# A change to a kernel

A Trainium2 kernel in raw Bass. Each change is traced through the code before it is run; then its result is given, and at the end why.

## The inputs

From the reference program:

~~~python
kernel_name = 'mk_decoder_preln_d2_seqx_r8_c795b5'
~~~

The reference program's inputs, by name, type and shape:

~~~text
x: float32 [4, 256, 256]
ctx_512: float32 [4, 512, 64]
L0_attn_q1_w: float32 [256, 256]
L0_attn_k1_w: float32 [256, 256]
L0_attn_q2_w: float32 [256, 256]
L0_attn_k2_w: float32 [256, 256]
L0_attn_v_w: float32 [256, 256]
L0_attn_o_w: float32 [256, 256]
L0_attn_lambda_param: float32 [16]
L0_xattn_Wq: float32 [2048, 256]
L0_xattn_w_kc_q: float32 [16, 128, 192]
L0_xattn_w_kc_kv: float32 [16, 128, 64]
L0_xattn_W_qr: float32 [16, 192, 64]
L0_xattn_W_kr: float32 [16, 64, 64]
L0_xattn_Wo: float32 [256, 2048]
L0_ffn_gate_weight: float32 [64, 256]
L0_ffn_inv_mapping: int32 [8, 8]
L0_ffn_mask_up_W: float32 [8, 256, 8]
L0_ffn_gate_W: float32 [8, 176, 256]
L0_ffn_gate_qa: float32 [8, 8, 8, 256]
L0_ffn_gate_qb: float32 [8, 8, 176, 8]
L0_ffn_gate_scale: float32 [8, 176]
L0_ffn_up_W: float32 [8, 176, 256]
L0_ffn_up_qa: float32 [8, 8, 8, 256]
L0_ffn_up_qb: float32 [8, 8, 176, 8]
L0_ffn_up_scale: float32 [8, 176]
L0_ffn_down_W: float32 [8, 256, 176]
L0_ffn_down_qa: float32 [8, 8, 8, 176]
L0_ffn_down_qb: float32 [8, 8, 256, 8]
L0_ffn_down_scale: float32 [8, 256]
L0_ffn_sh_gate_W: float32 [352, 256]
L0_ffn_sh_up_W: float32 [352, 256]
L0_ffn_sh_down_W: float32 [256, 352]
L1_attn_W_in: float32 [1024, 256]
L1_attn_conv_w: float32 [512, 1, 4]
L1_attn_conv_b: float32 [512]
L1_attn_W_out: float32 [256, 512]
L1_attn_W_mlp1: float32 [1024, 256]
L1_attn_W_mlp2: float32 [256, 1024]
L1_xattn_Wq: float32 [2048, 256]
L1_xattn_w_kc_q: float32 [16, 128, 192]
L1_xattn_w_kc_kv: float32 [16, 128, 64]
L1_xattn_W_qr: float32 [16, 192, 64]
L1_xattn_W_kr: float32 [16, 64, 64]
L1_xattn_Wo: float32 [256, 2048]
L1_ffn_w_gate: float32 [704, 256]
L1_ffn_w_up: float32 [704, 256]
L1_ffn_w_down: float32 [256, 704]
L1_ffn_up_reorder_index: int32 [256]
L1_ffn_down_reorder_index: int32 [704]
~~~

## The kernel

This version passes the check below. Parts that the changes do not touch are left out, as marked.

~~~python
from contextlib import ExitStack
import concourse.bass as bass
from concourse import mybir
P = 128
NB, S, D = 4, 256, 256
T = NB * S
TB = S // P
NT = T // P
KD = D // P
H = 16
HD = D // H
LC = 512
LT = LC // P
DC, DCQ, R, KH = 64, 192, 64, 128
QH = DCQ // 2
EPS = 1e-5
DI, TAPS, MLP = 512, 4, 1024
XPAD = S + TAPS - 1
FI = 704
FC = (FI + P - 1) // P
FH = FI // 2
# ... lines 22 to 26 left out
NX, NE, MK, MR, MI, TOPK = 64, 8, 8, 8, 176, 6
# ... lines 28 to 37 left out
PLACE = {e: i for i, e in enumerate(ORDER)}
# ... lines 39 to 56 left out
    n = 1
    for d in dims:
        n *= d
    ap = region[base:base + rows, start:start + n // 2].bitcast(dt)
    names = ["a", "b", "c", "d"][:len(dims)]
    if len(dims) > 1:
        ap = ap.rearrange(f"p ({' '.join(names)}) -> p {' '.join(names)}",
                          **dict(zip(names[1:], dims[1:])))
    return ap
def schedule():
    ev = []
    add = lambda *e: ev.append(e)
    n = NB * H
    def folds(layer, c, part):
        if part == 0:
            add("fold_n", layer, c)
        elif part == 1 and layer == 0:
            add("fold_l", c)
        elif part == 2 and layer == 0:
            add("fold_z", c)
        elif part in (1, 2):
            add("fold_y", c, part - 1)
# ... lines 79 to 89 stand in the diff
        if 3 <= i < n + 3:
            add("a_turn", i - 3)
        if i < n:
            add("a_exp", i)
        if 2 <= i <= n + 1:
            add("a_mix", i - 2)
        if 1 <= i <= n:
            add("a_inverse", i - 1)
            add("a_scale", i - 1)
        if i >= 7 and (i - 7) % 4 == 0:
            add("a_heads", (i - 7) // 4)
# ... lines 101 to 109 stand in the diff
                add("a_v", b + 1)
        if i < n and i % 4 < 2 and i // 4 + 1 < n // 4:
            add(("a_q", "a_k")[i % 4], i // 4 + 1)
        if i < NB:
            add("rope", i)
        if i < n and at in FOLDS_AT:
            folds(0, b, FOLDS_AT.index(at))
    forward = {}
    def tokens(b, first):
        steps = [(k, ("f_quant", b, k)) for k in range(3)] + [(3, ("f_xt", b)), (4, ("f_sel", b))]
        for t in range(TB):
            m = TB * b + t
            steps += [(5 + 4 * t + k, e) for k, e in (
                (0, ("f_g", m, 0)), (0, ("f_g", m, 1)), (1, ("f_u", m, 0)), (1, ("f_u", m, 1)), (1, ("f_silu", m)),
                (2, ("f_product", m)), (3, ("f_scale", m)), (4, ("f_rescale", m)), (5, ("f_exponent", m)),
                (6, ("f_sum", m)), (7, ("f_round", m)), (8, ("f_t", m)), (9, ("f_y", m)), (10, ("f_add", m)))]
# ... lines 126 to 132 stand in the diff
            b, g = divmod(p, H // 2)
            if L == 0:
                add("x_q", b, g)
            else:
                add("r_g", b, g, 0)
                if p >= 1:
                    add("r_q", *divmod(p - 1, H // 2))
                add("r_g", b, g, 1)
        ahead = AHEAD[L]
        add("xt", "BE"[L], 0)
# ... lines 143 to 149 stand in the diff
                add("x_scores", L, i)
            if 3 <= i < n + 3:
                add("x_turn", L, i - 3, 0)
                add("x_turn", L, i - 3, 1)
            if i < n:
                add("x_exp", L, i)
            if 1 <= i <= n:
                add("x_norm", L, i - 1)
            if i >= 6 and i % 2 == 0 and i - 6 < n:
                add("x_heads", L, (i - 6) // 2)
            p = i // 2 + ahead
            b, g = divmod(p, H // 2)
            if L == 0 and i % 2 == 1 and p < n // 2:
                add("x_q", b, g)
            if L == 1 and i % 2 == 1 and p <= n // 2:
                if p < n // 2:
                    add("r_g", b, g, 0)
                add("r_q", *divmod(p - 1, H // 2))
            if L == 1 and i % 2 == 0 and ahead < p <= n // 2:
                add("r_g", *divmod(p - 1, H // 2), 1)
            if i >= 21 and (i - 21) % H == 0:
                add("x_out", L, (i - 21) // H, 0)
# ... lines 172 to 177 stand in the diff
                for e in gating((i - 22) // H).get((i - 22) % H, ()):
                    add(*e)
            if L == 1:
# ... lines 181 to 187 stand in the diff
    shared = [("m_sg", 0), ("m_su", 0), ("m_sg", 1), ("m_su", 1), ("m_sy", 0), ("m_sg", 2), ("m_su", 2), ("m_sy", 1),
              ("m_sg", 3), ("m_su", 3), ("m_sy", 2), ("m_sy", 3)]
    after = {1: last[0:1], 2: last[1:2], 3: last[2:4], 5: last[4:5], 6: last[5:7], 9: last[7:8]}
    for k, e in enumerate(shared):
        add(*e)
# ... lines 193 to 203 stand in the diff
    for what, first in ((0, 0), (1, 2), (2, 4), (3, 11)):
        for c in range(FC):
            prepare[first + c // 3].append(("w_fetch", what, c))
    rest = [("w_dmax",), ("w_dall",)] + [("w_quant", 2, p) for p in range(4)]
    for k, e in enumerate(rest):
        prepare[5 + k].append(e)
    for a in range(2):
        rest = [("w_quant", a, p) for p in range(6)] + [("w_turn", a), ("w_gather", a, 0), ("w_gather", a, 1),
                                                        ("w_row", a)]
        for k, e in enumerate(rest):
            prepare[11 + 10 * a + k].append(e)
    for i in range(len(m) + 5):
        if i < len(m):
            if m[i][1] == 0:
                add("m_wx", m[i][0])
            add("m_xe", *m[i])
        if 1 <= i <= len(m):
            add("m_a", *m[i - 1])
        if 2 <= i <= len(m) + 1:
            add("m_g", *m[i - 2])
        if i >= 4 and i % 2 == 0 and i - 4 < len(m):
            add("m_a2", *m[i - 4])
# ... lines 226 to 245 stand in the diff
        else:
            add(*e)
    latent(1)
# ... lines 249 to 255 stand in the diff
    return ev
PE_STEPS = {"xt", "a_q", "a_k", "a_v", "a_scores", "a_turn", "a_heads", "a_out",
            "kv_turn", "fold_n", "fold_l", "fold_z", "fold_y", "fold_u",
            "m_gate", "m_wdt", "m_flat", "m_wt", "m_sg", "m_su", "m_sy", "m_wx", "m_xe", "m_a", "m_g", "m_a2",
            "m_y", "d_x", "d_z", "d_out", "d_m1", "d_m2",
            "w_count", "w_turn", "w_gather", "w_row", "f_xt", "f_sel", "f_g", "f_u", "f_t", "f_y",
            "x_q", "x_scores", "x_turn", "x_heads", "x_out", "r_g", "r_q"}
WIDE, TURN, HEADS, QUERIES, ANY = (0, 2), (2, 2), (4, 1), (5, 1), (6, 4)
RINGS = {n: ring for ring, names in (
    (WIDE, ("a_scores", "x_scores", "fold_y", "w_turn", "w_gather", "w_row")),
    (HEADS, ("a_heads", "x_heads")),
    (QUERIES, ("a_q", "a_k", "x_q", "r_g"))) for n in names}
SLOTS = 10
def area(s):
    if s < 2:
        return s, 0
    if s < 6:
        return s // 2 + 1, 512 * (s % 2)
    return s - 6, 0
def decoder(nc, d, out):
    steps = schedule()
    slot_of, use_of = {}, {}
    used = {ring: 0 for ring in (WIDE, TURN, HEADS, QUERIES, ANY)}
    switch = {}
    last, attention = [{}, {}], True
    for e in steps:
        if e[0] in PE_STEPS:
            if e in (("m_sg", 0), ("xt", "E", 0)):
                attention = e[0] == "xt"
                switch[e] = list(last[attention].values())
            if e[0] == "f_xt" and e[1] == NB - 1:
                attention = False
                switch[e] = list(last[attention].values())
            ring = RINGS.get(e[0], TURN) if attention else ANY
            first, size = ring
            slot_of[e], use_of[e] = first + used[ring] % size, used[ring] // size
# ... lines 292 to 297 stand in the diff
            return ctx.enter_context(nc.sbuf_tensor(name, shape, dt))
        def sem(name):
            return ctx.enter_context(nc.semaphore(name))
        X = sb("X", [P, NT, D])
        XN = sb("XN", [P, NT, D])
        XT = sb("XT", [P, KD, T])
        ident = sb("ident", [P, P])
        work = sb("work", [P, 20 * 1024])
        stats = sb("stats", [P, 2, TB, 6])
        mv = sb("mv", [P, 2, TB, 2])
        rstd = sb("rstd", [P, 2, 2, TB])
        neg_half = sb("neg_half", [P, TB])
        psum = [ctx.enter_context(nc.psum_tensor(f"banks{2 * s}_{2 * s + 1}", [P, 1024], F32)) for s in range(4)]
        def view(e, *dims, rows=P, base=0):
            tensor, start = area(slot_of[e])
            return carve(psum[tensor], start, *dims, rows=rows, base=base)
        def halfwords(e, *dims):
            tensor, start = area(slot_of[e])
            return carve_as(psum[tensor], start, BF16, *dims)
        o = 0
        a_wq = carve(work, o, KD, 4, P); o += 1024
        a_wk = carve(work, o, KD, 4, P); o += 1024
# ... lines 320 to 332 left out
        fold = sb("fold", [P, 10 * 1024])
        Z = carve(fold, 0, KD, H * DC)
        Y = carve(fold, 0, KD, H // 2, 3, P)
        N = carve(fold, KD * H * DCQ, H, 2, DC)
        U = carve(fold, KD * H * DCQ + H * 2 * DC, H // 2, D)
# ... lines 338 to 345 left out
        kv = carve(fold, 2048, NB * LT, DC)
        kv_m = carve(fold, 3072, NB * LT, DC)
        k_cos = carve(fold, 4096, LT, DC)
        k_sin = carve(fold, 4352, LT, DC)
        L = carve(fold, 5632, 4, DC)
        expert = carve(staged[:, :, :].rearrange("p a b -> p (a b)"), 0, EXPERTS, EXPERT)
        m_mu = carve(fold, KD * H * DCQ, NE, P)
        m_WX = carve(fold, 0, 3, T)
        m_sgw = carve(fold, 2048, KD, 3 * P)
        m_suw = carve(fold, 2816, KD, 3 * P)
        m_sdw = carve(fold, 3584, 3, D)
        m_pick = carve(fold, 4352, NE, P)
        m_gw = carve(fold, 5376, KD, NX)
        m_sel = carve(fold, 5504, NX, rows=NX)
# ... lines 360 to 364 left out
        w_Q = carve_as(fold, 8192, BF16, FC, D)
        w_QT = carve_as(fold, 8960, BF16, KD, FI)
        w_urow = carve(fold, 7168, D).bitcast(I32)
        w_iota = carve(fold, 7424, D)
# ... lines 369 to 394 left out
        f_T = [carve(work, at, FI) for at in (16896, 17600, 18304)]
        f_E = [carve(work, at, FI) for at in (19008, 19712, 14848)]
        f_s = sb("f_s", [P, 2, 3, NT])
        d_win = carve(work, 13312, KD, 2 * DI)
        d_wout = carve(work, 15360, DI // P, D)
        d_w1 = carve(work, 16384, KD, MLP)
        d_w2 = carve(work, 18432, MLP // P, D)
        d_conv = sb("d_conv", [P, DI // P, TAPS])
        d_bias = sb("d_bias", [P, DI // P])
        o = 0
        d_N = carve(work, o, 2 * TB, D); o += 1024
        d_XP = carve(work, o, 2, DI // P, XPAD); o += 2 * DI // P * XPAD
        d_C = carve(work, o, 2, DI // P, S)
        d_Z = [carve(side, 1408, DI // P, S), carve(work, 9792, DI // P, S)]
# ... lines 409 to 423 left out
        m_mx = carve(work, o, NT, NE); o += 64
        m_sum = carve(work, o, NT, NE); o += 64
        m_rsum = carve(work, o, NT, NE); o += 64
# ... lines 427 to 436 left out
        m_scal = carve(work, o, NT, NE); o += 64
# ... lines 438 to 450 left out
        dve_step = sem("dve_step")
# ... lines 452 to 458 left out
        norm_rstd = sem("norm_rstd")
        normed = sem("normed")
# ... lines 461 to 469 left out
        d_conv_ready = sem("d_conv_ready")
# ... lines 471 to 494 left out
        expert_loaded = [sem(f"expert_loaded{f}") for f in range(NE)]
# ... lines 496 to 509 left out
        def full(eng, e):
            eng.wait_ge(slot_full[slot_of[e]], use_of[e] + 1)
# ... lines 512 to 515 left out
        def kv_keys(b, half, t):
            return x_KT[DC * half:DC * half + DC, b % 2, :].rearrange("p (c t k) -> p c t k", t=2, k=P)[:, :, t, :]
# ... lines 518 to 520 left out
        def kv_slot(e, half):
            return view(e, LT // 2, P)[DC * half:DC * half + DC]
# ... lines 523 to 530 left out
        def _(sp):
# ... lines 532 to 562 left out
            for f in range(NE):
# ... lines 564 to 574 left out
            sp.dma_start(d_conv[:, :, :], d["d_conv"]).then_inc(d_loaded, 16)
            sp.dma_start(d_bias[:, :], d["d_bias"]).then_inc(d_loaded, 16)
            full(sp, ("m_y", NE - 1, NB - 1))
            for c in range(4):
# ... lines 579 to 581 left out
                if c == 3:
                    full(sp, ("d_out", NB - 1))
# ... lines 584 to 591 left out
        def _(pool):
# ... lines 593 to 596 left out
            def norm(e):
                _, kind, b = e
                n = norm_no[(kind, b)]
                pool.wait_ge(norm_stats, n + 1)
                if kind in "GH":
                    ins = pool.tensor_scalar(rstd[:, n % 2, 0, :], mv[:, n % 2, :, 1], 1e-24, 1.0 / D,
                                             ALU.max, ALU.mult)
                else:
                    ins = pool.tensor_scalar(rstd[:, n % 2, 0, :], mv[:, n % 2, :, 1], EPS, None, ALU.add)
# ... lines 606 to 608 left out
                pool.tensor_tensor(rstd[:, n % 2, 1, :], rstd[:, n % 2, 0, :], neg_half[:, :], ALU.pow)\
                    .then_inc(norm_rstd, 1)
# ... lines 611 to 634 left out
            def w_fetch(e):
# ... lines 636 to 642 left out
                elif what == 1:
# ... lines 644 to 663 left out
                    taken(pool, ("f_u", n, x))
                pool.wait_ge(f_silu, n + 1)
                pool.tensor_tensor(f_T[n % 3], f_T[n % 3], f_SG[:, n % 2, :], ALU.mult).then_inc(f_product, 1)
            def f_sum(e):
                n = e[1]
                pool.wait_ge(f_exponents, n + 1)
                pool.tensor_tensor(f_T[n % 3], f_T[n % 3], f_E[n % 3], ALU.add).then_inc(f_summed, 1)
            def f_add(e):
                n = e[1]
                taken(pool, ("f_y", n))
                pool.tensor_tensor(X[:, n, :], X[:, n, :], f_Y[:, n % 2, :], ALU.add).then_inc(x_done, 1)
            def a_scale(e):
                i = e[1]
                pool.wait_ge(a_inverted, i + 1)
                if i >= 4:
                    full(pool, ("a_turn", i - 4))
                pool.tensor_tensor(a_A[:, i % 4], a_P[:, i % 3, :, 0, :],
                                   by_map(a_r, i)[:, :, 0].unsqueeze(2).to_broadcast([P, 2, S]), ALU.mult)\
                    .then_inc(a_scaled, 1)
            tail = {"rope": rope, "a_scale": a_scale, "w_start": w_start, "w_fetch": w_fetch, "w_dall": w_dall, "f_product": f_product_, "f_sum": f_sum, "f_add": f_add}
            for e in steps:
                if e[0] == "norm":
# ... lines 686 to 692 stand in the diff
                if e[0] == "r_g":
                    r, c = e[2] % 2, rotated(e[3])
                    taken(pool, e)
                    pool.tensor_tensor(r_R[:, r, c], r_R[:, r, c], r_M[:, r, c], ALU.add).then_inc(r_ready, 1)
                if e[0] == "m_gate" and e[1] == 0:
                    for f in range(EXPERTS):
                        scale_expert(f)
                if e[0] == "m_y" and e[2] == NB - 1 and e[1] + EXPERTS < NE:
                    scale_expert(e[1] + EXPERTS)
        @block.scalar
        def _(act):
            act.dma_start(ident[:, :], d["ident"]).then_inc(consts_loaded, 16)
            act.dma_start(qmask[:, :], d["qmask"]).then_inc(consts_loaded, 16)
            act.dma_start(neg_lambda[:, :], d["a_lambda"].partition_broadcast(P)).then_inc(consts_loaded, 16)
            def xt(e):
                b = e[2]
                full(act, e)
                free(act.activation(XT[:, :, b * S:(b + 1) * S], view(e, KD, S), ACT.Copy), e)
            def a_q(e):
                full(act, e)
                if e[1] == 0:
                    act.wait_ge(consts_loaded, 48)
                for m in range(2):
                    ins = act.activation(a_QM[:, e[1] % 2, m, :], view(e, S), ACT.Copy, scale=qmask[:, m:m + 1])
                free(ins, e)
            def a_v(e):
# ... lines 719 to 721 left out
                for t in range(TB):
                    dst = a_V[:, b % 2, t, :].rearrange("p (h c) -> p h c", c=32)[:, :, 0:HD]
                    src = view(e, TB, H, HD)[:, t]
                    ins = act.activation(dst, src, ACT.Copy)
                free(ins, e)
            def a_exp(e):
                i = e[1]
                scores = ("a_scores", i)
# ... lines 730 to 747 left out
            def kv_turn(e):
                _, lay, b = e
                full(act, e)
                for t in range(2):
                    for half in range(2):
                        ins = act.activation(kv_keys(b, half, t), kv_slot(e, t), ACT.Copy)
# ... lines 754 to 772 left out
            def m_gate(e):
# ... lines 774 to 793 left out
            def m_wt(e):
                b = e[1]
                full(act, e)
                for half in range(2):
                    ins = act.activation(m_WT[NX * half:NX * half + NX, b * S:(b + 1) * S], view(e, S, rows=NX),
# ... lines 799 to 815 left out
            def d_x(e):
# ... lines 817 to 821 left out
                if b >= 2:
                    act.wait_ge(d_conv_ready, DI // P * (b - 1))
                free(act.activation(d_XP[:, b % 2, :, TAPS - 1:XPAD], view(e, DI // P, S), ACT.Copy), e)
            def d_z(e):
# ... lines 826 to 829 left out
                free(act.activation(d_Z[b % 2], view(e, DI // P, S), ACT.Silu), e)
            def d_silu(e):
                b = e[1]
                act.wait_ge(d_conv_ready, DI // P * (b + 1))
                for c in range(DI // P):
                    ins = act.activation(d_C[:, b % 2, c, :], d_C[:, b % 2, c, :], ACT.Silu, bias=d_bias[:, c:c + 1])
                ins.then_inc(d_silu_ready, 1)
            def d_m1(e):
                _, b, half = e
                full(act, e)
                free(act.activation(d_M[:, b % 2, 4 * half:4 * half + 4, :], view(e, 4, S), ACT.Relu), e)
# ... lines 841 to 845 left out
            def fold_y(e):
# ... lines 847 to 849 left out
                for h in range(2):
                    src = view(e, 2, 512)[:, h, 0:KD * DCQ].rearrange("p (k q) -> p k q", k=KD)
                    act.activation(Y[:, :, g, 2 * h, :], src[:, :, 0:P], ACT.Copy)
                    for x in range(2):
                        at = 64 * x + 32 * h
                        ins = act.activation(Y[:, :, g, 1, at:at + 32], src[:, :, P + 32 * x:P + 32 * x + 32],
                                             ACT.Copy)
                free(ins, e)
            def w_turn(e):
                full(act, e)
                src = halfwords(e, KD, FC * P)[:, :, 0:FI]
                free(act.activation(w_QT, src, ACT.Copy), e)
            def w_gather(e):
                _, a, k = e
                full(act, e)
                src = view(e, 2, 512)[:, :, 0:FH]
                free(act.activation(w_in[a][:, k, :].rearrange("p (a b) -> p a b", a=2), src, ACT.Copy), e)
            def f_xt(e):
                full(act, e)
                src = halfwords(e, KD, S)
                free(act.activation(f_XT[:, e[1] % 2], src, ACT.Copy), e)
# ... lines 871 to 877 left out
            def f_rescale(e):
                n = e[1]
                act.wait_ge(f_inverse, n + 1)
                act.activation(f_T[n % 3], f_T[n % 3], ACT.Copy, scale=f_s[:, 1, 2, n:n + 1]).then_inc(f_scaled, 1)
            def x_norm(e):
                _, lay, i = e
                if lay == 1:
                    act.wait_ge(x_inverted, i + 1)
                    for a in range(2):
                        ins = act.activation(x_P[:, i % 3, a, :], x_P[:, i % 3, a, :], ACT.Copy,
                                             scale=x_r[:, i % 4, a:a + 1])
                    ins.then_inc(x_norm_ready, 1)
            def f_t(e):
                n = e[1]
                full(act, e)
                src = halfwords(e, FC, P)
                act.activation(f_TT[:, n % 2, 0:FC - 1, :], src[:, 0:FC - 1, :], ACT.Copy)
                free(act.activation(f_TT[0:FI - (FC - 1) * P, n % 2, FC - 1, :],
                                    src[0:FI - (FC - 1) * P, FC - 1, :], ACT.Copy), e)
            todo = {"xt": xt, "a_q": a_q, "a_v": a_v, "a_exp": a_exp, "a_turn": a_turn,
# ... lines 898 to 901 left out
                    "fold_u": copy_to(lambda e: U[:, 2 * e[2]:2 * e[2] + 2, :], 2, D),
                    "m_gate": m_gate, "m_flat": m_flat, "m_su": m_su, "m_wx": m_wx, "m_g": m_g,
                    "d_x": d_x, "d_z": d_z, "d_silu": d_silu, "d_m1": d_m1, "fold_y": fold_y,
                    "w_turn": w_turn, "w_gather": w_gather,
                    "w_row": copy_to(lambda e: w_rows[e[1]], FI),
                    "f_xt": f_xt, "f_sel": copy_to(lambda e: f_XS[:, e[1] % 2], KD, S),
                    "f_silu": f_silu_, "f_rescale": f_rescale, "f_t": f_t, "x_norm": x_norm,
                    "m_wdt": copy_to(lambda e: m_wdT[:, e[1] * S:(e[1] + 1) * S], S, rows=NX),
                    "m_wt": m_wt,
                    "x_exp": x_exp, "x_turn": x_turn}
            for e in steps:
                if e[0] in todo:
                    todo[e[0]](e)
        @block.vector
        def _(dve):
            chain, tap = [0], {}
            def link(ins):
                chain[0] += 1
                ins.then_inc(dve_step, 1)
                dve.wait_ge(dve_step, chain[0])
            def norm(e):
# ... lines 923 to 928 stand in the diff
                                                       op1=ALU.mult, accum_out=mv[:, n % 2, t, 1:2])
                        if t == TB - 1:
# ... lines 931 to 944 stand in the diff
                for t in range(TB):
# ... lines 946 to 952 stand in the diff
                        .then_inc(normed, 1)
            def a_k(e):
                full(dve, e)
                free(dve.tensor_copy(a_KT[:, e[1] % 2, :], view(e, S)), e)
            def a_heads(e):
                full(dve, e)
                free(dve.tensor_copy(a_OT[:, e[1] % 4, :], view(e, S)), e)
            def x_out(e):
                _, lay, b, t = e
                full(dve, e)
                x = X[:, TB * b + t, :]
                free(dve.tensor_tensor(x, view(e, D), x, ALU.add), e)
                taken(dve, e)
            def a_scores(e):
                i = e[1]
                full(dve, e)
                dve.tensor_reduce(a_nm[:, i % 4, :], view(e, 4, S), AX.X, ALU.max, negate=True)\
                    .then_inc(a_max_ready, 1)
            def a_inverse(e):
                i = e[1]
                h = i // 2 * 2 % H
# ... lines 974 to 976 left out
                taken(dve, ("a_scores", i))
# ... lines 978 to 980 left out
            def a_mix(e):
# ... lines 982 to 1015 left out
            def m_gate(e):
# ... lines 1017 to 1024 left out
            def m_top(e):
                _, b, t = e
                ts, n = slice(TB * b, TB * b + TB), TB * b + t
                if t == 0:
                    taken(dve, ("m_gate", b))
# ... lines 1030 to 1042 left out
            def spread(ap, b):
                return per_group(ap, b).unsqueeze(2).to_broadcast([P, TB * NE, MK])
# ... lines 1045 to 1100 left out
                                       ALU.mult), e)
            def m_a2(e):
                full(dve, e)
                for j in range(2):
                    i = PLACE[e[1:]] + j
                    f, b = ORDER[i]
                    rows = slice(64 * j, 64 * j + 64)
                    ins = dve.tensor_tensor(m_H[64:P, i % 4, 1, :], view(e, S)[rows],
                                            m_WX[rows, f % 3, b * S:(b + 1) * S], ALU.mult)
                free(ins, e)
            def m_y(e):
                _, f, b = e
                full(dve, e)
                for t in range(TB):
                    n = TB * b + t
                    ins = dve.scalar_tensor_tensor(out=X[:, n, :], in0=view(e, TB, D)[:, t],
                                                   scalar=m_scal[:, n, f:f + 1], in1=X[:, n, :],
                                                   op0=ALU.mult, op1=ALU.add)
                free(ins, e)
                taken(dve, e)
            def d_x(e):
                b = e[1]
# ... lines 1123 to 1148 stand in the diff
                n = XN[:, TB * b:TB * b + TB, :]
                free(dve.tensor_tensor(n, view(e, TB, D), n, ALU.add), e)
                taken(dve, e)
            def d_m2(e):
                b = e[1]
                xb = X[:, TB * b:TB * b + TB, :]
                link(dve.tensor_tensor(xb, xb, XN[:, TB * b:TB * b + TB, :], ALU.add))
                residual(e)
            def r_g(e):
                _, b, g, a = e
                j = H // 2 * b + g
                full(dve, e)
                if j == 0 and a == 0:
                    dve.wait_ge(r_tables, 32)
                if j >= 2 and a == 0:
                    full(dve, ("r_q", *divmod(j - 2, H // 2)))
                    dve.wait_ge(r_ready, 2 * (j - 1))
                c, q = rotated(a), view(e, 2 - a, S)
                dve.tensor_tensor(r_R[:, j % 2, c, :], q, r_cos[:, 0:2 - a, :], ALU.mult)
                for half in range(2):
                    to, of = slice(64 * half, 64 * half + 64), slice(64 - 64 * half, P - 64 * half)
                    ins = dve.tensor_tensor(r_M[to, j % 2, c, :], q[of], r_sin[to, 0:2 - a, :], ALU.mult)
# ... lines 1171 to 1201 left out
            def w_scaled(a, part):
# ... lines 1203 to 1209 left out
                elif part == 0:
# ... lines 1211 to 1215 left out
                elif part == 1:
# ... lines 1217 to 1225 left out
            def w_quant(e):
# ... lines 1227 to 1231 left out
                elif part == first:
                    exponents(w, w_tmp)
                elif part == first + 1:
# ... lines 1235 to 1238 left out
            def f_quant(e):
                _, b, part = e
                v = f_X[:, b % 2]
                if part == 0:
                    dve.wait_ge(normed, TB * (norm_no[("F", b)] + 1))
                    link(dve.tensor_tensor(v, XN[:, TB * b:TB * b + TB, :],
# ... lines 1245 to 1248 left out
                elif part == 1:
# ... lines 1250 to 1258 left out
            def dequantise(e, a, dst):
                _, n, x = e
                at = slice(x * FH, x * FH + FH)
                full(dve, e)
                free(dve.scalar_tensor_tensor(out=dst[:, at], in0=view(e, FH), scalar=f_s[:, 0, 1, n:n + 1],
                                              in1=w_rows[a][:, at], op0=ALU.mult, op1=ALU.mult), e)
# ... lines 1265 to 1280 left out
            def f_exponent(e):
                n = e[1]
                dve.wait_ge(f_scaled, n + 1)
                link(dve.tensor_scalar(f_E[n % 3].bitcast(I32), f_T[n % 3].bitcast(I32), EXPONENT, None,
                                       ALU.bitwise_and))
                dve.tensor_scalar(f_E[n % 3], f_E[n % 3], FP8_NORMAL, FP8_ROUND, ALU.max, ALU.mult)\
                    .then_inc(f_exponents, 1)
            def f_round(e):
                n = e[1]
                dve.wait_ge(f_summed, n + 1)
                if n >= 2:
                    full(dve, ("f_t", n - 2))
                dve.tensor_tensor(f_TQ[:, n % 2, :], f_T[n % 3], f_E[n % 3], ALU.subtract).then_inc(f_rounded, 1)
            def f_y(e):
                n = e[1]
                full(dve, e)
                if n >= 2:
                    dve.wait_ge(x_done, n - 1)
                free(dve.scalar_tensor_tensor(out=f_Y[:, n % 2, :], in0=view(e, D), scalar=f_s[:, 1, 1, n:n + 1],
                                              in1=w_drow, op0=ALU.mult, op1=ALU.mult), e)
            todo = {"w_count": w_count, "w_dmax": w_dmax, "w_quant": w_quant, "f_quant": f_quant, "f_g": f_g,
                    "f_u": f_u, "f_scale": f_scale, "f_exponent": f_exponent, "f_round": f_round, "f_y": f_y,
# ... lines 1303 to 1309 stand in the diff
                if e[0] in todo:
                    todo[e[0]](e)
        @block.tensor
        def _(pe):
            def group(o, pairs):
                for n, (l, r) in enumerate(pairs):
                    ins = pe.matmul(o, l, r, start=(n == 0), stop=(n == len(pairs) - 1))
                return ins
            def xt(e):
                _, kind, b = e
                if xt_no[(kind, b)] == 0:
                    pe.wait_ge(consts_loaded, 48)
                pe.wait_ge(normed, TB * (norm_no[(kind, b)] + 1))
                o = view(e, KD, TB, P)
# ... lines 1324 to 1330 stand in the diff
                return ins
            def batch(b):
                return XT[:, :, b * S:(b + 1) * S]
            def a_in(w):
                def f(e):
                    b, g = divmod(e[1], 4)
                    if e[1] == 0:
                        pe.wait_ge(*((aq_weights, 16) if e[0] == "a_q" else (a_weights, 48)))
                        taken(pe, ("xt", "A", 0))
                    elif g == 0:
                        taken(pe, ("xt", "A", b))
                    return group(view(e, S), [(w[:, k, g, :], batch(b)[:, k]) for k in range(KD)])
                return f
            def a_v(e):
                b = e[1]
                for t in range(TB):
                    ins = group(view(e, TB, D)[:, t], [(batch(b)[:, k, t * P:(t + 1) * P], a_wv[:, k, :])
                                                       for k in range(KD)])
                return ins
            def a_scores(e):
                i = e[1]
                p, t = divmod(i, 2)
                n = i // 4
                if i % 4 == 0:
                    taken(pe, ("a_q", n))
                    taken(pe, ("a_k", n))
# ... lines 1357 to 1371 left out
            def a_heads(e):
# ... lines 1373 to 1383 left out
            def a_out(e):
                b = e[1]
                for g in range(4):
                    taken(pe, ("a_heads", 4 * b + g))
# ... lines 1388 to 1435 left out
            def x_q(e):
# ... lines 1437 to 1439 left out
                taken(pe, ("xt", "B", b))
# ... lines 1441 to 1480 left out
            def m_gate(e):
                b = e[1]
                taken(pe, ("xt", "C", b))
# ... lines 1484 to 1524 left out
            def part(f, at, *dims, **kw):
                return carve(expert[:, f % EXPERTS, :], at, *dims, **kw)
            def m_wx(e):
# ... lines 1528 to 1531 left out
                for half in range(2):
                    rows = slice(NX * half, NX * half + NX)
                    ins = pe.matmul(view(e, 2, 512)[:, half], m_pick[rows, f, :],
                                    m_WT[rows, 512 * half:512 * half + 512], start=True, stop=True)
# ... lines 1536 to 1564 left out
            def m_a2(e):
# ... lines 1566 to 1568 left out
                for c, n in enumerate((P, ML)):
                    for j, (f, b) in enumerate(pair):
# ... lines 1571 to 1583 left out
            def wide_in(w, at):
                def f(e):
                    b = e[1]
                    c0 = at(e)
# ... lines 1588 to 1592 left out
            def d_x(e):
                taken(pe, ("xt", "G", e[1]))
                pe.wait_ge(d_loaded, 96)
                return wide_in(d_win, lambda e: 0)(e)
            def d_out(e):
                b = e[1]
                pe.wait_ge(d_gated, b + 1)
                for t in range(TB):
                    ins = group(view(e, TB, D)[:, t], [(d_C[:, b % 2, c, t * P:(t + 1) * P], d_wout[:, c, :])
                                                       for c in range(DI // P)])
                return ins
            def d_m1(e):
                taken(pe, ("xt", "H", e[1]))
                return wide_in(d_w1, lambda e: 4 * e[2])(e)
            def d_m2(e):
                b = e[1]
                taken(pe, ("d_m1", b, 1))
# ... lines 1610 to 1623 left out
            def r_g(e):
# ... lines 1625 to 1627 left out
                taken(pe, ("xt", "E", b))
# ... lines 1629 to 1707 left out
            todo = {"w_count": w_count, "w_turn": w_turn, "w_gather": w_gather, "w_row": w_row, "f_xt": f_xt,
                    "f_sel": f_sel, "f_g": hidden, "f_u": hidden, "f_t": f_t, "f_y": f_y,
                    "d_x": d_x, "d_z": wide_in(d_win, lambda e: 4), "d_out": d_out, "d_m1": d_m1, "d_m2": d_m2,
                    "fold_y": fold_y, "r_g": r_g, "r_q": r_q,
                    "m_gate": m_gate, "m_wdt": m_wdt, "m_flat": m_flat, "m_wt": m_wt, "m_sg": shared_in(m_sgw),
                    "m_su": shared_in(m_suw), "m_sy": m_sy, "m_wx": m_wx, "m_xe": m_xe, "m_a": m_a, "m_g": m_g, "m_a2": m_a2,
                    "m_y": m_y,
                    "xt": xt, "a_q": a_in(a_wq), "a_k": a_in(a_wk), "a_v": a_v, "a_scores": a_scores, "a_turn": a_turn,
                    "a_heads": a_heads, "a_out": a_out, "kv_turn": kv_turn, "fold_n": fold_n, "fold_l": fold_l,
                    "fold_z": fold_z, "fold_u": fold_u, "x_q": x_q, "x_scores": x_scores, "x_turn": x_turn,
                    "x_heads": x_heads, "x_out": x_out}
            for e in steps:
# ... lines 1720 to 1726 left out
def host_layout(i):
# ... lines 1728 to 1758 left out
    rest = [np.r_[64:QH], np.r_[QH + 64:DCQ]]
    both = np.concatenate([rest[0], rest[0], rest[1], rest[1]])
    a["r_cos"], a["r_sin"] = (np.stack([w.T[main], w.T[both]], axis=1) for w in (cos, sin))
    chunks = np.zeros((8, P, CHUNK), np.float32)
    for lay in range(2):
# ... lines 1764 to 1770 left out
        else:
            kc = w["w_kc_q"].transpose(1, 0, 2)[:, :, np.concatenate([main] + rest)]
            wide = np.zeros((R, H, 2, 2, 2, 32), np.float32)
            for h in range(H):
                wide[:, h, 0] = qr[:, h, main].reshape(R, 2, 2, 32)
                for x in range(2):
                    wide[:, h, 1, x, h % 2] = qr[:, h, rest[x]]
            qr = wide
        for c in range(4):
            h = slice(4 * c, 4 * c + 4)
            for at, v in ((CQR, qr), (CKR, kr), (CKC, kc), (CWQ, wq), (CKV, kvw), (CWO, wo)):
                part = v[:, h].reshape(v.shape[0], -1)
                chunks[4 * lay + c, :part.shape[0], at:at + part.shape[1]] = part
    a["chunks"] = chunks
    a["d_win"] = rows(f("L1_attn_W_in").T, KD)
    a["d_wout"] = rows(f("L1_attn_W_out").T, DI // P)
    a["d_w1"] = rows(f("L1_attn_W_mlp1").T, KD)
    a["d_w2"] = rows(f("L1_attn_W_mlp2").T, MLP // P)
    a["d_conv"] = rows(f("L1_attn_conv_w").reshape(DI, TAPS), DI // P)
    a["d_bias"] = f("L1_attn_conv_b").reshape(DI // P, P).T
# ... lines 1791 to 1806 left out
    mu = np.zeros((KD, NX, NE, P), np.float32)
    pick = np.zeros((2, NX, NE, P), np.float32)
    for e in range(NE):
        mu[:, MK * e:MK * (e + 1), e, :] = q["mask_up_W"][e].T.reshape(MK, KD, P).transpose(1, 0, 2)
        for k in range(MK):
            for half in (0, 64):
                pick[:, MK * e + k, e, half + MR * k:half + MR * (k + 1)] = 1.0
    mu, pick = mu.reshape(P, NE, P), pick.reshape(P, NE, P)
    a["m_mu"], a["m_pick"] = mu, pick
    ex = np.zeros((NE, P, EXPERT), np.float32)
    for e in range(NE):
# ... lines 1818 to 1853 left out
def kernel(**inputs):
# ... lines 1855 to 1859 left out
    for name, a in host_layout(inputs).items():
        arrays[f"in_{name}"] = a
        aps[name] = nc.dram_tensor(f"in_{name}", a.shape, mybir.dt.from_np(a.dtype), kind="ExternalInput").ap()
    out = nc.dram_tensor("out_x", (NB, S, D), F32, kind="ExternalOutput").ap()
# ... lines 1864 to 1866 left out
~~~

## The check

Each version is built for the chip and then run in the instruction-level simulator with its race detector on. The run must end, and the outputs must be finite and agree with the reference within bounds. A version can fail by a data race, a semaphore race, a deadlock, NaN or inf, wrong values, a read of memory that it has not written, or a refusal by the build. The simulator fills memory that was never written with NaN and refuses most reads of bytes that still belong to an earlier tile.

## Change 1, to the kernel above

~~~diff
--- before.py
+++ after.py
@@ -79,11 +79,12 @@
         elif part == 3:
             add("fold_u", layer, c)
     add("norm", "A", 0)
+    add("scale", "A", 0)
     add("xt", "A", 0)
     add("a_q", 0)
     add("a_k", 0)
     add("a_v", 0)
-    for i in range(n + 5):
+    for i in range(n + 6):
         b, at = divmod(i, H)
         if i < n:
             add("a_scores", i)
@@ -101,9 +102,13 @@
         if i >= 20 and (i - 20) % H == 0:
             add("a_out", (i - 20) // H)
             add("norm", "B", (i - 20) // H)
+        if i >= 21 and (i - 21) % H == 0:
+            add("scale", "B", (i - 21) // H)
         if b + 1 < NB:
             if at == 2:
                 add("norm", "A", b + 1)
+            elif at == 3:
+                add("scale", "A", b + 1)
             elif at == 5:
                 add("xt", "A", b + 1)
             elif at == 10:
@@ -126,7 +131,7 @@
         for k, e in steps:
             forward.setdefault(first + k, []).append(e)
     for b in range(NB - 1):
-        tokens(b, H * b + 23)
+        tokens(b, H * b + 24)
     def latent(L):
         nxt = "CF"[L]
         def queries(p):
@@ -143,7 +148,7 @@
         add("kv_turn", L, 0)
         for p in range(ahead):
             queries(p)
-        for i in range(n + 7):
+        for i in range(n + 8):
             if i % H == 4 and i // H + 1 < NB:
                 add("xt", "BE"[L], i // H + 1)
             if i < n:
@@ -172,6 +177,8 @@
             if i >= 22 and (i - 22) % H == 0:
                 add("x_out", L, (i - 22) // H, 1)
                 add("norm", nxt, (i - 22) // H)
+            if i >= 23 and (i - 23) % H == 0:
+                add("scale", nxt, (i - 23) // H)
             if i < n and i % H == H // 2 and i // H + 1 < NB:
                 add("kv_turn", L, i // H + 1)
             if L == 0 and i >= 23 and (i - 22) // H < NB - 1:
@@ -181,7 +188,7 @@
                 for e in forward.pop(i, ()):
                     add(*e)
     def gating(b):
-        return {1: [("xt", "C", b)], 2: [("m_gate", b)], 3: [("m_top", b, 0)], 4: [("m_top", b, 1)],
+        return {2: [("xt", "C", b), ("m_gate", b)], 3: [("m_top", b, 0)], 4: [("m_top", b, 1)],
                 5: [("m_wdt", b)], 6: [("m_flat", b)], 7: [("m_soft", b)], 8: [("m_wt", b)]}
     latent(0)
     last = [e for es in gating(NB - 1).values() for e in es]
@@ -193,11 +200,17 @@
         for g in after.get(k, ()):
             add(*g)
     m = ORDER
-    inner = {31: [("norm", "G", 0)], 32: [("xt", "G", 0), ("d_x", 0)],
-             33: [("d_z", 0), ("norm", "G", 1), ("d_conv", 0, 0)],
-             34: [("xt", "G", 1), ("d_x", 1), ("d_conv", 0, 1)],
-             35: [("d_z", 1), ("d_silu", 0), ("norm", "G", 2), ("d_conv", 1, 0)],
-             36: [("xt", "G", 2), ("d_x", 2), ("d_out", 0), ("norm", "H", 0), ("d_conv", 1, 1), ("d_silu", 1)]}
+    both = lambda kind, b: [("norm", kind, b), ("scale", kind, b)]
+    inner = {30: both("D", 0) + both("G", 0), 31: [("xt", "G", 0), ("d_x", 0)],
+             32: [("d_conv", 0, 0), ("d_z", 0), ("norm", "D", 1), ("d_conv", 0, 1), ("scale", "D", 1),
+                  ("norm", "G", 1), ("d_conv", 0, 2), ("scale", "G", 1)],
+             33: [("xt", "G", 1), ("d_x", 1), ("d_conv", 0, 3), ("d_silu", 0)],
+             34: [("d_conv", 1, 0), ("d_z", 1), ("norm", "D", 2), ("d_conv", 1, 1), ("scale", "D", 2),
+                  ("norm", "G", 2), ("d_conv", 1, 2), ("scale", "G", 2), ("d_gate", 0)],
+             35: [("d_out", 0), ("xt", "G", 2), ("d_x", 2), ("norm", "H", 0), ("d_conv", 1, 3), ("scale", "H", 0),
+                  ("d_silu", 1)],
+             36: [("d_z", 2), ("norm", "D", 3), ("d_conv", 2, 0), ("scale", "D", 3), ("norm", "G", 3),
+                  ("d_conv", 2, 1), ("scale", "G", 3), ("d_gate", 1)]}
     prepare = {i: [] for i in range(len(m) + 5)}
     prepare[0].append(("w_start",))
     prepare[1].append(("w_count",))
@@ -226,20 +239,21 @@
         if i >= 5:
             f, b = m[i - 5]
             add("m_y", f, b)
-            if f == NE - 1:
-                add("norm", "D", b)
         for e in prepare[i] + inner.get(i, []):
             add(*e)
-    rest = [("d_z", 2), ("norm", "G", 3), ("d_conv", 2, 0), ("d_out", 1), ("xt", "G", 3), ("norm", "H", 1), ("d_conv", 2, 1),
-            ("d_silu", 2), ("xt", "H", 0), ("d_m1", 0, 0), ("d_m1", 0, 1), ("fold", 0, 0), ("fold", 0, 1),
-            ("d_x", 3), ("d_conv", 3, 0), ("fold", 0, 2), ("fold", 0, 3),
-            ("d_m2", 0), ("norm", "E", 0), ("d_z", 3), ("d_conv", 3, 1), ("d_silu", 3), ("fold", 1, 0), ("fold", 1, 1),
-            ("xt", "H", 1), ("d_m1", 1, 0), ("d_m1", 1, 1), ("d_out", 2), ("norm", "H", 2),
-            ("fold", 1, 2), ("fold", 1, 3), ("d_m2", 1), ("norm", "E", 1), ("fold", 2, 0), ("fold", 2, 1),
-            ("xt", "H", 2), ("d_m1", 2, 0), ("d_m1", 2, 1), ("d_out", 3), ("norm", "H", 3),
-            ("fold", 2, 2), ("fold", 2, 3), ("d_m2", 2), ("norm", "E", 2), ("fold", 3, 0), ("fold", 3, 1),
-            ("xt", "H", 3), ("d_m1", 3, 0), ("d_m1", 3, 1), ("fold", 3, 2), ("fold", 3, 3),
-            ("d_m2", 3), ("norm", "E", 3)]
+    rest = [("xt", "H", 0), ("d_m1", 0, 0), ("d_m1", 0, 1),
+            ("d_out", 1), ("norm", "H", 1), ("d_conv", 2, 2), ("scale", "H", 1), ("d_conv", 2, 3), ("d_silu", 2),
+            ("xt", "G", 3), ("d_x", 3), ("d_m2", 0), ("norm", "E", 0), ("d_conv", 3, 0), ("scale", "E", 0),
+            ("d_z", 3), ("d_conv", 3, 1), ("d_gate", 2), ("d_conv", 3, 2),
+            ("xt", "H", 1), ("d_m1", 1, 0), ("d_conv", 3, 3), ("d_silu", 3), ("d_m1", 1, 1),
+            ("d_out", 2), ("norm", "H", 2), ("scale", "H", 2), ("fold", 0, 0), ("fold", 0, 1), ("d_gate", 3),
+            ("d_m2", 1), ("norm", "E", 1), ("scale", "E", 1), ("xt", "H", 2), ("d_m1", 2, 0), ("d_m1", 2, 1),
+            ("d_out", 3), ("norm", "H", 3), ("scale", "H", 3), ("fold", 0, 2), ("fold", 0, 3),
+            ("d_m2", 2), ("norm", "E", 2), ("scale", "E", 2), ("fold", 1, 0), ("fold", 1, 1),
+            ("xt", "H", 3), ("d_m1", 3, 0), ("d_m1", 3, 1), ("fold", 1, 2), ("fold", 1, 3),
+            ("d_m2", 3), ("norm", "E", 3), ("scale", "E", 3),
+            ("fold", 2, 0), ("fold", 2, 1), ("fold", 2, 2), ("fold", 2, 3),
+            ("fold", 3, 0), ("fold", 3, 1), ("fold", 3, 2), ("fold", 3, 3)]
     for e in rest:
         if e[0] == "fold":
             folds(1, *e[1:])
@@ -249,7 +263,7 @@
     tokens(NB - 1, 0)
     late = {}
     for i, es in forward.items():
-        late.setdefault(i - (n + 7) if i >= n + 7 else i, []).extend(es)
+        late.setdefault(i - (n + 8) if i >= n + 8 else i, []).extend(es)
     for i in sorted(late):
         for e in late[i]:
             add(*e)
@@ -292,6 +306,8 @@
             used[ring] += 1
             last[not attention][slot_of[e]] = e
     norm_no = {e[1:]: n for n, e in enumerate(e for e in steps if e[0] == "norm")}
+    gh = [e[1:] for e in steps if e[0] == "norm" and e[1] in "GH"]
+    gh_no = {e: n for n, e in enumerate(gh)}
     xt_no = {e[1:]: n for n, e in enumerate(e for e in steps if e[0] == "xt")}
     with ExitStack() as ctx:
         def sb(name, shape, dt=F32):
@@ -686,7 +702,7 @@
                     norm(e)
                 if e[0] in tail:
                     tail[e[0]](e)
-                if e[0] == "d_silu":
+                if e[0] == "d_gate":
                     b = e[1]
                     pool.wait_ge(d_silu_ready, b + 1)
                     pool.tensor_tensor(d_C[:, b % 2], d_C[:, b % 2], d_Z[b % 2], ALU.mult).then_inc(d_gated, 1)
@@ -923,6 +939,8 @@
                 _, kind, b = e
                 n = norm_no[(kind, b)]
                 if kind in "GH":
+                    if kind == "G":
+                        dve.wait_ge(normed, TB * (norm_no[("D", b)] + 1))
                     for t in range(TB):
                         src = XN[:, TB * b + t, :]
                         ins = dve.scalar_tensor_tensor(out=d_J, in0=src, scalar=1.0, in1=src, op0=ALU.mult,
@@ -931,14 +949,6 @@
                             ins.then_inc(norm_stats, 1)
                         else:
                             link(ins)
-                    dve.wait_ge(norm_rstd, n + 1)
-                    if b >= 2:
-                        full(dve, ("xt", kind, b - 2))
-                    elif kind == "H":
-                        full(dve, ("xt", "G", b + 2))
-                    for t in range(TB):
-                        dve.tensor_scalar(d_N[:, TB * (b % 2) + t, :], XN[:, TB * b + t, :],
-                                          rstd[:, n % 2, 1, t:t + 1], None, ALU.mult).then_inc(normed, 1)
                     return
                 if kind == "A":
                     dve.wait_ge(x_loaded[b], 16)
@@ -946,7 +956,18 @@
                     link(dve.bn_stats(stats[:, n % 2, t, :], X[:, TB * b + t, :]))
                     dve.bn_aggr(mv[:, n % 2, t, :], stats[:, n % 2, t, :]).then_inc(norm_stats, 1) \
                         if t == TB - 1 else link(dve.bn_aggr(mv[:, n % 2, t, :], stats[:, n % 2, t, :]))
+            def scale(e):
+                _, kind, b = e
+                n = norm_no[(kind, b)]
                 dve.wait_ge(norm_rstd, n + 1)
+                if kind in "GH":
+                    g = gh_no[(kind, b)]
+                    if g >= 2:
+                        full(dve, ("xt", *gh[g - 2]))
+                    for t in range(TB):
+                        dve.tensor_scalar(d_N[:, TB * (g % 2) + t, :], XN[:, TB * b + t, :],
+                                          rstd[:, n % 2, 1, t:t + 1], None, ALU.mult).then_inc(normed, 1)
+                    return
                 for t in range(TB):
                     dve.tensor_scalar(XN[:, TB * b + t, :], X[:, TB * b + t, :], mv[:, n % 2, t, 0:1],
                                       rstd[:, n % 2, 1, t:t + 1], ALU.subtract, ALU.mult)\
@@ -1123,26 +1144,25 @@
                 if b == 0:
                     dve.memset(d_XP[:, :, :, 0:TAPS - 1].rearrange("p a b c -> p (a b) c"), 0.0).then_inc(m_pads, 1)
             def d_conv_(e):
-                _, b, half = e
-                if half == 0:
+                _, b, j = e
+                if j == 0:
                     taken(dve, ("d_x", b))
                     if b >= 2:
                         full(dve, ("d_out", b - 2))
-                for j in (0, 1) if half == 0 else (2, 3):
-                    for c in range(DI // P):
-                        x, w = d_XP[:, b % 2, c, j:j + S], d_conv[:, c, j:j + 1]
-                        if j == 0:
-                            ins = dve.tensor_scalar(d_C[:, b % 2, c, :], x, w, None, ALU.mult)
-                        else:
-                            dve.wait_ge(dve_step, tap[b, j - 1, c])
-                            ins = dve.scalar_tensor_tensor(out=d_C[:, b % 2, c, :], in0=x, scalar=w,
-                                                           in1=d_C[:, b % 2, c, :], op0=ALU.mult, op1=ALU.add)
-                        if j == TAPS - 1:
-                            ins.then_inc(d_conv_ready, 1)
-                        else:
-                            chain[0] += 1
-                            tap[b, j, c] = chain[0]
-                            ins.then_inc(dve_step, 1)
+                for c in range(DI // P):
+                    x, w = d_XP[:, b % 2, c, j:j + S], d_conv[:, c, j:j + 1]
+                    if j == 0:
+                        ins = dve.tensor_scalar(d_C[:, b % 2, c, :], x, w, None, ALU.mult)
+                    else:
+                        dve.wait_ge(dve_step, tap[b, j - 1, c])
+                        ins = dve.scalar_tensor_tensor(out=d_C[:, b % 2, c, :], in0=x, scalar=w,
+                                                       in1=d_C[:, b % 2, c, :], op0=ALU.mult, op1=ALU.add)
+                    if j == TAPS - 1:
+                        ins.then_inc(d_conv_ready, 1)
+                    else:
+                        chain[0] += 1
+                        tap[b, j, c] = chain[0]
+                        ins.then_inc(dve_step, 1)
             def d_out(e):
                 b = e[1]
                 full(dve, e)
@@ -1303,7 +1323,7 @@
                     "d_x": d_x, "d_conv": d_conv_, "d_out": d_out, "d_m2": d_m2, "r_g": r_g,
                     "m_gate": m_gate, "m_top": m_top, "m_flat": m_flat_, "m_soft": m_soft, "m_su": m_su, "m_xe": m_xe, "m_a": m_a, "m_g": m_g,
                     "m_a2": m_a2, "m_y": m_y, "m_sy": residual,
-                    "norm": norm, "a_k": a_k, "a_heads": a_heads, "a_scores": a_scores, "a_inverse": a_inverse, "a_mix": a_mix,
+                    "norm": norm, "scale": scale, "a_k": a_k, "a_heads": a_heads, "a_scores": a_scores, "a_inverse": a_inverse, "a_mix": a_mix,
                     "a_out": residual,
                     "x_scores": x_scores, "x_norm": x_norm, "x_heads": x_heads, "x_out": x_out}
             for e in steps:
@@ -1324,7 +1344,7 @@
                 for t in range(TB):
                     for k in range(KD):
                         if kind in "GH":
-                            src = d_N[:, TB * (b % 2) + t, k * P:(k + 1) * P]
+                            src = d_N[:, TB * (gh_no[kind, b] % 2) + t, k * P:(k + 1) * P]
                         else:
                             src = XN[:, TB * b + t, k * P:(k + 1) * P]
                         ins = pe.transpose(o[:, k, t, :], src, ident[:, :])
~~~

### Trace

1. The hunks, in order.
   - Schedule: a "scale" event now follows each "norm" for A, B and `nxt`. Loops grow to `n + 6` and `n + 8`, `tokens` starts at `H*b+24`, and `xt C` moves to gating key 2.
   - `inner` and `rest` are rewritten. `d_conv` is split into four taps, `d_gate` is new, norm D moves into `inner`, and layer-1 folds move later. The `late` offset is now `n + 8`.
   - `gh`/`gh_no` number the G/H norms.
   - Pool's gate multiply moves from `d_silu` to `d_gate`.
   - DVE `norm` is split into `norm` and `scale`. It touches `mv`, `rstd`, `normed` and `d_N` (slot `g % 2`), and G gains a wait.
   - `d_conv_` takes one tap per event. `todo` gains `scale`. PE `xt` reads slot `gh_no % 2`.

2. Does `normed` still count in `norm_no` order? PE waits `TB * (norm_no + 1)`, so scales must run in norm order.
   - First loop: A1 norm i=2, scale i=3; A2 18/19; B0 20/21; B3 68/69. No norm falls between a norm and its scale.
   - Latent: 22/23 up to 70/71.
   - Inner: D0, G0, D1, G1, D2, G2, H0, D3, G3, each with its scale before the next norm. Rest: H1, E0, H2, E1, H3, E2, E3, likewise.
   - The counts agree.

3. Do the longer loops reach the last scales without adding stray events? Scale B3 is at 69 and `range(70)` includes it. Scale at 71 is inside `range(72)`. At i=69, `(69-7)%4` is 2, so there is no `a_heads`. At 71, `x_heads` needs even i, and for `r_q` p is at least 35, above 32. Gating at 71 gives `(71-22)//16 = 3`, which is excluded. Closed.

4. Gating and `last`: key 2 holds two events, so flattening still gives eight in the old order, and the `after` slices still match. Batch 0's `xt C` is at i=24, after the scale at 23. `tokens(0)` starts at 24, also after scale F0. `tokens(2)` runs 56 to 75; leftovers 72..75 map to 0..3, as 71..74 did under the old offset.

5. `mv`/`rstd` reuse: scale n waits `norm_rstd >= n+1`, and Pool raises that after `norm_stats >= n+1`. Could Pool overwrite `rstd[n%2]` for n+2 too early? It needs `norm_stats >= n+3`, raised by DVE after scale n in a strict FIFO. Ordered.

6. `d_N` slots. `gh` is G0, G1, G2, H0, G3, H1, H2, H3, so g is 0 to 7.
   - G2 waits xt G0 (i=31); H0 waits xt G1 (33); G3 waits xt G2 (35).
   - H1 waits xt H0 (first in `rest`); H2 waits xt G3; H3 waits xt H1.
   - Each awaited transpose stands earlier in the schedule, so there is no cycle, and `full` means PE has finished reading the slot. PE reads the same `gh_no % 2`.

7. G after D: `src = XN[...]` is read by `norm` G right after scale D on the same engine. The Trainium skill's Vector engine page says the DRAIN does not make a same-engine read-after-write safe without a semaphore. The new `dve.wait_ge(normed, TB * (norm_no[("D", b)] + 1))` supplies one, already due from that scale. For H, `d_out` ends with `taken(dve, e)`, so its XN add has landed.

8. Does norm D stand after the last expert add? Before, it followed `m_y(NE-1, b)`; now D0 is at 30, D1 at 32, D2 at 34, D3 at 36. With `m[i-5]`, expert 7 must be placed by 25, 27, 29, 31. `ORDER` is left out. The old norm G at 31, 33, 35 bounds places to 26, 28, 30, and `m_a2` handles adjacent pairs. An order ending (6,b),(7,b) gives exactly 25, 27, 29, 31. Nothing printed contradicts it.

9. The convolution. `tap[b, j-1, c]` is always set earlier: taps 0..3 of each batch appear in ascending order.
   - Conv (0,0) at 32 follows d_x 0 at 31, via `taken`.
   - Conv (2,0) waits d_out 0 at 35, before 36. Conv (3,0) waits d_out 1, earlier in `rest`.
   - d_x 2 (35) waits `d_conv_ready >= 4`, met by (0,3) at 33. d_x 3 waits 8, met by (1,3) at 35.
   - `d_silu` b waits `4(b+1)`; each (b,3) precedes it. No deadlock.

10. The gate. Pool waits `d_silu_ready >= b+1`; ACT issued `d_z` b before `d_silu` b in all four batches, and ScalarE is strict FIFO. `d_gate` b precedes `d_out` b each time. `d_Z[0]` is rewritten by d_z 2 (36), after d_gate 0 (34); d_z 3 follows d_gate 1. The wait inside `d_z` is in left-out lines, but the order lets it be met.

11. XT reuse. xt G0 at 31 replaces batch 0, last needed by the experts' `m_xe` for that batch, whose read of XT is on DVE, before scale G0; PE's xt waits `normed` from that scale, and ACT writes after `full`. xt H b follows d_x b and d_z b on PE, and matmuls finish in order; `xt E` follows all d_m1.

12. `d_M`: d_m1 2 follows d_m2 0 and d_m1 3 follows d_m2 1 on PE. With H0 at 35, the first `d_M` write can overlap DVE's last `m_y`, which reads `m_scal`. Do the two share bytes? Both offsets are in left-out lines; nothing printed makes them overlap.

13. Loads: PE's `d_loaded >= 96` is asked one trip earlier. SP's wait before those loads is left out. At c == 3 SP waits `d_out` 3, which precedes every fold of chunk 3. Folds now run later within `rest`, and their writes into `fold` still come after the expert work in the schedule, not before.

14. Slots: Pool, ACT, DVE and PE walk one `steps` list, so slot and use numbers agree, and each new wait points backwards in it. The moved operands keep engines and shapes; Pool's multiply has only SBUF operands.

15. Weighing: no fault was reached. The riskiest new access is `norm` G reading XN straight behind scale D, closed by the `normed` wait; the `gh` slot rotation is closed by `full(dve, ("xt", *gh[g - 2]))`. What remains is hidden aliasing in `work` and the unseen `ORDER`. The forecast is that it passes.

Verdict before the run: it passes the check (chance of passing: 79 in 100).

### Result

The version passed the check. It also gave the right result on a Trainium2 chip.

## Why change 1 passed

A near version failed with a data race:

~~~text
RaceCondition: Single-core race (core 0)
READ(XN) without proper synchronization with prior op WRITE(XN) which is DVE instruction #1067, but this READ is only synchronized with DVE instructions through #1066.
Prior Instruction I-5426 : DVE TensorScalarPtr wait:S[norm_rstd]>=13 out=[dt.float32@XN_set:[[2048, 128], [1, 256]]] in=[dt.float32@X_set:[[2048, 128], [1, 256]], dt.float32@mv_set:[[8, 128], [1, 1]], dt.float32@rstd_set+2:[[8, 128], [1, 1]]] op0=AluOpType.subtract reverse0=False op1=AluOpType.mult reverse1=False apply_transpose=False is_tensor_scalar_addr=False is_scalar_tensor_tensor=False is_tensor_tensor_scan=False negate_second_output=False  update:S[normed]++1
[cut]
~~~

From that version to this one:

~~~diff
--- before.py
+++ after.py
@@ -940,4 +940,6 @@
                 n = norm_no[(kind, b)]
                 if kind in "GH":
+                    if kind == "G":
+                        dve.wait_ge(normed, TB * (norm_no[("D", b)] + 1))
                     for t in range(TB):
                         src = XN[:, TB * b + t, :]
~~~

The place most easily broken is the D-then-G pair on the Vector engine. In `inner`, `both("D", 0) + both("G", 0)` puts norm G directly behind scale D. Scale D writes `XN[:, TB * b + t, :]` with `.then_inc(normed, 1)`, and norm G then reads it through `src = XN[:, TB * b + t, :]`. Both run on one engine, but the Trainium skill's Vector engine page says its drain does not make a same-engine read-after-write safe without a semaphore. The page measures this for consecutive operations and finds that one operation between them removes the stale read. The write in the message is that of tile 0, with tile 1's write issued behind it, so the race detector asks for the wait even there.

The line that holds it is `dve.wait_ge(normed, TB * (norm_no[("D", b)] + 1))`. Scale runs in `norm_no` order with TB = 2 increments per norm, so the wait is met only once both D writes have landed.

The near version lacks exactly this wait. Its message names a DVE write of XN from X, `mv` and `rstd` with subtract and mult, waiting `norm_rstd`>=13 and raising `normed`: the form of scale for a kind other than G or H. The read was synchronised only through #1066, one short of the write, #1067. The reading instruction is cut off; likely it is norm G's `scalar_tensor_tensor`, since the added wait stands just before it.

The trace in hindsight. Step 7 decided it: it named the read of XN behind scale D and the new wait that orders it, which the near version's message confirms. Its number agrees: the wait asks for 2 per norm through norm D.

Recounted: `gh` gives g from 0 to 7; `range(70)` holds 69 and `range(72)` holds 71; tokens(2) begins at 56.

Step 8 rested on the left-out `ORDER`, step 10 on the unseen wait in `d_z`, step 12 on unseen offsets of `m_scal` and `d_M`, and step 13 on SP's unseen wait. The pass in the simulator and the right result on the chip settle these for this version as run. Step 12's overlap raised no race.

To carry over. When a change moves a Vector-engine reader directly behind the Vector instruction that writes its input, look for a semaphore wait that covers the writer's last increment, since program order on that engine does not make the read safe.
